# A change to a kernel

A Trainium2 kernel in raw Bass. Each change is traced through the code before it is run; then its result is given, and at the end why.

## The inputs

From the reference program:

~~~python
kernel_name = 'mk_adj_resnorm_d4_adj_r2_419e8f'
~~~

The reference program's inputs, by name, type and shape:

~~~text
x: float32 [64, 128, 256]
adj: float32 [64, 128, 128]
nodemask: bool [64, 128]
L0_gnn_W_qkv: float32 [256, 1536]
L0_gnn_W_out: float32 [512, 256]
L0_gnn_b_out: float32 [256]
L1_gnn_W1: float32 [512, 256]
L1_gnn_b1: float32 [512]
L1_gnn_gamma: float32 [512]
L1_gnn_beta: float32 [512]
L1_gnn_W2: float32 [256, 512]
L1_gnn_b2: float32 [256]
L2_gnn_Wv: float32 [256, 256]
L2_gnn_bv: float32 [256]
L2_gnn_aw: float32 [512, 1]
L2_gnn_ab: float32 [1]
L2_gnn_Wk: float32 [3, 256, 256]
L2_gnn_bk: float32 [3, 256]
L3_gnn_W: float32 [256, 512]
~~~

## The kernel

This version passes the check below. Parts that the changes do not touch are left out, as marked.

~~~python
from contextlib import ExitStack
import concourse.bass as bass
from concourse import mybir
F32 = mybir.dt.float32
F32R = mybir.dt.float32r
BF16 = mybir.dt.bfloat16
U8 = mybir.dt.uint8
ALU = mybir.AluOpType
ACT = mybir.ActivationFunctionType
AX_X = mybir.AxisListType.X
AX_XY = mybir.AxisListType.XY
P = 128
HEADS = 8
DH = 64
MIX = 0.33
LN_EPS = 1e-5
DEG_EPS = 1e-6
DEN_EPS = 1e-12
TINY = 1.2e-38
SLOPE = 0.2
BIG = float(2.0 ** 100)
def gnn_stack_kernel(nc, x, adj, nodemask, W_qkv, W_out, b_out, W1, b1, gamma, beta, W2, b2,
                     Wv, bv, aw, ab, Wk, bk, W3, out):
    NG, N, D = x.shape
    G = 2
    ITERS = NG // G
    DC = D // P
    INNER = HEADS * DH
    IC = INNER // P
    DHID = W1.shape[0]
    HC = DHID // P
    QKB = 2 * INNER // P
    SCALE = float(DH) ** -0.5
    VX = DH + 1
    assert N == P and D == 256 and DHID == 512 and INNER == 512 and QKB == 8
    ctx = ExitStack()
    with ctx:
        free = nc.sbuf_bytes_remaining - 64
        arena = ctx.enter_context(nc.sbuf_tensor("arena", [P, free // 4], F32))
        arena_base = (nc.sbuf_base - free + 31) // 32 * 32
        place = [arena_base]
        def at(name, shape, dt=F32, keep=True):
            size = 1
            for n in shape[1:]:
                size *= n
            size *= {F32: 4, F32R: 4, BF16: 2, U8: 1}[dt]
            t = nc.alloc_sbuf_tensor_at(name, shape, dt, offset=place[0])
            place[0] += (size + 31) // 32 * 32
            assert place[0] <= arena_base + free - 32, (name, place[0])
            return t
        def pair(name, shape):
            return at(name + "_hi", shape, F32R), at(name + "_lo", shape, F32R)
# ... lines 53 to 85 left out
        HT = at("HT", [P, G, P])
        BHT = at("BHT", [P, G, P])
        DHn = at("DHn", [P, G, P])
        DHT = at("DHT", [P, G, P])
        AT = at("AT", [P, G, P])
# ... lines 91 to 166 left out
        PS = ctx.enter_context(nc.psum_tensor("PS", [P, 8, 512], F32))
        bA, bB, bD, bC, bE, bP, bQ, bR = range(8)
        def sem(name):
            return ctx.enter_context(nc.semaphore(name))
# ... lines 171 to 214 left out
        DVE_FSTEPS, DVE_BSTEPS, POOL_FSTEPS, POOL_BSTEPS = 7 + 3 * G, 4 + 9 * G, 1 + G, 2 + 4 * G
        class Steps:
            def __init__(self, eng, counter, i, per_group):
                self.eng, self.counter, self.i, self.per_group, self.n = eng, counter, i, per_group, 0
            def count(self, ins):
                self.n += 1
                ins.then_inc(self.counter, 1)
                return self.n
            def wait(self, n):
                self.eng.wait_ge(self.counter, self.i * self.per_group + n)
            def done(self, ins):
                self.wait(self.count(ins))
# ... lines 227 to 235 left out
        FIRST_FROM_PSUM = len(splits)
# ... lines 237 to 241 left out
        FIRST_FROM_SBUF = len(splits)
# ... lines 243 to 246 left out
        FIRST_DERIVED = len(splits)
# ... lines 248 to 255 left out
        N_SPLITS = len(splits)
        N_COPIES = 4
        N_SMALL = 3
# ... lines 259 to 262 left out
        def set_up_done(eng):
            eng.wait_ge(set_hi, N_SPLITS)
            eng.wait_ge(set_lo, N_SPLITS - (FIRST_DERIVED - FIRST_FROM_SBUF))
            eng.wait_ge(set_pool_lo, FIRST_DERIVED - FIRST_FROM_SBUF)
            eng.wait_ge(set_copy, N_COPIES)
            eng.wait_ge(set_small, N_SMALL)
            eng.wait_ge(pool_const, 13)
            eng.wait_ge(ld_vec, 16 * 3)
        dve_past, pool_past = sem("dve_past"), sem("pool_past")
        def settle(eng):
            eng.sem_inc(dve_past if eng is nc.vector else pool_past, 1)
# ... lines 274 to 281 left out
            def load_group(i):
                sp.dma_start(adj_in[:], ag[:, bass.ds(i * G, G), :]).then_inc(a_in, 16)
                sp.dma_start(xin[:], xg[:, bass.ds(i * G, G), :]).then_inc(x_in, 16)
                sp.dma_start(mask_bc8[:], mask_rows[bass.ds(i, 1), :].rearrange("a n -> (a n)").partition_broadcast(P))\
                    .then_inc(m_in, 16)
# ... lines 287 to 294 left out
            def used(i):
                sp.wait_ge(pe_adjT, i + 1)
                sp.wait_ge(pe_xT0, i + 1)
                sp.wait_ge(dve_deg, i + 1)
                sp.wait_ge(dve_DH, i * G + G)
                sp.wait_ge(pool_resid0, i + 1)
                sp.wait_ge(act_mbc, i + 1)
                sp.wait_ge(act_mrow, i * 2 + 2)
            def store_group(j):
                sp.wait_ge(pool_out, j * G + G)
                sp.dma_start(og[:, bass.ds(j * G, G), :], xout[:]).then_inc(y_out, 16)
# ... lines 306 to 315 left out
        def _(pe):
            def mm3(dst, lhs, rhs, start=True, stop=True):
                pe.matmul(dst, lhs[0], rhs[0], start=start, stop=False)
                pe.matmul(dst, lhs[0], rhs[1], start=False, stop=False)
                return pe.matmul(dst, lhs[1], rhs[0], start=False, stop=stop)
            def both(t, *index):
                return t[0][index], t[1][index]
            A = slice(None)
            def set_up():
# ... lines 325 to 351 left out
                pe.wait_ge(set_lo, FIRST_FROM_SBUF)
                group(None, None, 0)
                pe.wait_ge(ld_wout, 16)
                for c in range(DC):
# ... lines 356 to 365 left out
                pe.transpose(PS[:, bB, 0:NG], maskf[:], ident[0:NG, 0:NG]).then_inc(set_pe, 1)
            def adjT_(i, j):
                pe.wait_ge(a_in, i * 16 + 16)
                if j is not None:
                    pe.wait_ge(dve_o2, j * G + 1)
                for g in range(G):
                    last = pe.transpose(PS[:, bA, g * P:(g + 1) * P], adj_in[:, g, :], ident[:])
                last.then_inc(pe_adjT, 1)
            def xT0_(i):
                pe.wait_ge(x_in, i * 16 + 16)
                pe.wait_ge(dve_O, i * G)
                for c in range(DC):
                    for g in range(G):
                        last = pe.transpose(PS[:, bE, (c * G + g) * P:(c * G + g + 1) * P],
                                            xin[:, g, c * P:(c + 1) * P], ident[:])
                last.then_inc(pe_xT0, 1)
            def qk_(i, k):
                bank = (bC, bD)[k % 2]
                if k == 0:
                    pe.wait_ge(act_xT0, i + 1)
                    pe.wait_ge(dve_xT0, i + 1)
                    pe.wait_ge(dve_O, i * G)
                if k == 1:
                    pe.wait_ge(dve_y0, i * G)
                if k >= 2:
                    pe.wait_ge(act_qk, i * 4 + k - 1)
                for m in range(2 * k, 2 * k + 2):
                    t, h = m // 4, 2 * (m % 4)
                    for c in range(DC):
                        last = mm3(PS[:, bank, (m % 2) * G * P:(m % 2 + 1) * G * P],
                                   both(wqk, A, c, t, slice(h, h + 2)), both(xT0, A, c),
                                   start=(c == 0), stop=(c == DC - 1))
                last.then_inc(pe_qk, 1)
            def D_(i):
                pe.wait_ge(act_adjT, i + 1)
                pe.wait_ge(dve_ax, i * G)
                pe.wait_ge(dve_HT, i + 1)
                pe.wait_ge(dve_wone, i + 1)
                for g in range(G):
                    last = pe.matmul(PS[:, bA, 2 * g:2 * g + 2], HT[:, g, :], wone[:, g, :], start=True, stop=True)
                last.then_inc(pe_D, 1)
            def v_(i, g):
                bv_, bo_ = ((bB, bD), (bE, bC))[g]
                for c in range(DC):
                    last = mm3(PS[:, bv_, :], both(xT0, A, c, g), both(wvo, A, c, slice(0, INNER)),
                               start=(c == 0), stop=(c == DC - 1))
                last.then_inc(pe_v, 1)
                pe.wait_ge(act_qk, i * 4 + 4)
                for c in range(DC):
                    last = mm3(PS[:, bo_, 0:D], both(xT0, A, c, g), both(wvo, A, c, slice(INNER, INNER + D)),
                               start=(c == 0), stop=(c == DC - 1))
                last.then_inc(pe_vo, 1)
            def DHT_(i):
                pe.wait_ge(dve_DH, i * G + G)
                for g in range(G):
                    last = pe.transpose(PS[:, bA, g * P:(g + 1) * P], DHn[:, g, :], ident[:])
                last.then_inc(pe_DHT, 1)
            def AT_(i):
                pe.wait_ge(act_DHT, i + 1)
                pe.wait_ge(pool_BHT, i * G + G)
                for g in range(G):
                    last = pe.matmul(PS[:, bA, g * P:(g + 1) * P], BHT[:, g, :], DHT[:, g, :], start=True, stop=True)
                last.then_inc(pe_AT, 1)
# ... lines 429 to 447 left out
            def PT_(i, t):
                pe.wait_ge(act_exp, i * G + t + 1)
                for h in range(HEADS):
                    last = pe.transpose(PS[:, (bB, bD)[h // 4], (h % 4) * P:(h % 4 + 1) * P], prob[:, t, h, :],
                                        ident[:])
                last.then_inc(pe_PT, 1)
            def PV_(i, t):
                if t == 0:
                    pe.wait_ge(dve_sub, i * G + G)
                    pe.wait_ge(act_v, i * G + G)
                pe.wait_ge(act_PT, i * G + t + 1)
                for slot in range(HEADS):
                    h = 2 * (slot % 4) + slot // 4
                    last = pe.matmul(PS[:, (bC, bE)[h // 4], (h % 4) * VX:(h % 4 + 1) * VX], probT[:, slot, :],
                                     vext[:, t, h, :], start=True, stop=True)
                last.then_inc(pe_PV, 1)
            def OT_(i, t, j):
                pe.wait_ge(dve_O, i * G + t + 1)
                if t == 0 and j is not None:
                    pe.wait_ge(act_E, j * 2 * G + 2 * G)
                for k in range(IC):
                    last = pe.transpose(PS[:, bP, k * P:(k + 1) * P], osb[:, 2 * k:2 * k + 2, :], ident[:])
                last.then_inc(pe_OT, 1)
            def W_(i, t):
                pe.wait_ge(act_OT, i * G + t + 1)
                pe.wait_ge(dve_OT, i * G + t + 1)
                if t == 0:
                    pe.wait_ge(pool_gT, i + 1)
                dst = PS[:, (bB, bD)[t], 0:D]
                for k in range(IC):
                    mm3(dst, both(oT, A, t, k), both(wout, A, k), start=(k == 0), stop=False)
                mm3(dst, both(gT, A, t), both(vo, A, t), start=False, stop=True).then_inc(pe_y0, 1)
            def ax_(j, g, n):
                if g == 1 and n is not None:
                    pe.wait_ge(act_adjT, n + 1)
                pe.wait_ge(dve_x1, j * G + g + 1)
                pe.wait_ge(act_AT, j + 1)
                for c in range(DC):
                    last = pe.matmul(PS[:, (bP, bA)[g], c * P:(c + 1) * P], x1[:, g, c * P:(c + 1) * P], AT[:, g, :],
                                     start=True, stop=True)
                last.then_inc(pe_ax, 1)
            def h_(j, g):
                pe.wait_ge(act_ax, j * G + g + 1)
                pe.wait_ge(dve_ax, j * G + g + 1)
                for c in range(DC):
                    last = mm3(PS[:, (bR, bP)[g], :], both(axT, A, g, c), both(w1t, A, c),
                               start=(c == 0), stop=(c == DC - 1))
                last.then_inc(pe_h, 1)
            def hT_(j, g):
                pe.wait_ge(dve_hn, j * G + g + 1)
                if g == 0:
                    pe.wait_ge(dve_o3, j * G)
                for k in range(HC):
                    last = pe.matmul(PS[:, (bQ, bR)[g], k * P:(k + 1) * P], hid[:, g, k * P:(k + 1) * P], AT[:, g, :],
                                     start=True, stop=True)
                last.then_inc(pe_hT, 1)
            def y1_(j, g):
                pe.wait_ge(act_hT, j * G + g + 1)
                pe.wait_ge(dve_hT, j * G + g + 1)
                for k in range(HC):
                    last = mm3(PS[:, (bP, bQ)[g], 0:D], both(hT, A, g, k), both(w2t, A, k),
                               start=(k == 0), stop=(k == HC - 1))
                last.then_inc(pe_y1, 1)
            def xT2_(j):
                pe.wait_ge(dve_x2, j * G + G)
                for c in range(DC):
                    for g in range(G):
                        last = pe.transpose(PS[:, bR, (c * G + g) * P:(c * G + g + 1) * P],
                                            x2[:, g, c * P:(c + 1) * P], ident[:])
                last.then_inc(pe_xT2, 1)
            def xT3_(j, g):
                pe.wait_ge(dve_x3, j * G + g + 1)
                for c in range(DC):
                    last = pe.transpose(PS[:, (bQ, bR)[g], c * P:(c + 1) * P], x3[:, g, c * P:(c + 1) * P], ident[:])
                last.then_inc(pe_xT3, 1)
            def Z_(j, g, i):
                if g == 0:
                    pe.wait_ge(act_xT2, j + 1)
                    pe.wait_ge(dve_xT2, j + 1)
                elif i is not None:
                    pe.wait_ge(act_AT, i + 1)
                for c in range(DC):
                    last = mm3(PS[:, (bP, bR)[g], :], both(xT2, A, c, g), both(wk01, A, c),
                               start=(c == 0), stop=(c == DC - 1))
                last.then_inc(pe_Z01, 1)
                for c in range(DC):
                    last = mm3(PS[:, (bQ, bA)[g], 0:D + 2], both(xT2, A, c, g), both(wk2, A, c),
                               start=(c == 0), stop=(c == DC - 1))
                last.then_inc(pe_Z2, 1)
            def si_(j):
                pe.wait_ge(act_Z01, j * G + 1)
                for c in range(DC):
                    last = mm3(PS[:, bP, 0:G * P], both(wi, A, c), both(xT2, A, c), start=(c == 0), stop=(c == DC - 1))
                last.then_inc(pe_si, 1)
            def T1_(j, g):
                pe.wait_ge(dve_al, j * G + g + 1)
                pe.wait_ge(act_Z2, j * G + g + 1)
                pe.wait_ge(dve_Z2, j * G + g + 1)
                pe.wait_ge(act_Z01, j * G + g + 1)
                mm3(PS[:, (bQ, bR)[g], 0:D + 2], both(alT, A, g), both(z2, A, g)).then_inc(pe_T1, 1)
            def T2_(j, g):
                pe.wait_ge(act_Y, j * G + g + 1)
                pe.wait_ge((dve_Yl, pool_Yl)[g], j + 1)
                mm3(PS[:, (bA, bQ)[g], 0:D], both(alT, A, g), both(yT, A, g)).then_inc(pe_T2, 1)
            def Z3_(j, g):
                pe.wait_ge(act_xT3, j * G + g + 1)
                pe.wait_ge(dve_xT3, j * G + g + 1)
                for c in range(DC):
                    last = mm3(PS[:, (bP, bA)[g], :], both(xT2, A, c, g), both(w3t, A, c),
                               start=(c == 0), stop=(c == DC - 1))
                last.then_inc(pe_Z3, 1)
            def T3_(j, g):
                pe.wait_ge(pool_aT, j + 1)
                pe.wait_ge(act_za, j * G + g + 1)
                pe.wait_ge(act_zb, j * G + g + 1)
                pe.wait_ge(dve_zb, j * G + g + 1)
                mm3(PS[:, (bQ, bE)[g], 0:D], both(aT, A, g), both(zb, A, g)).then_inc(pe_T3, 1)
            def group(i, j, n):
                F, B, L = i is not None, j is not None, n is not None
                if F:
                    qk_(i, 2)
                if B:
                    h_(j, 0)
                    h_(j, 1)
                if F:
                    qk_(i, 3)
                    D_(i)
                    v_(i, 0)
                if B:
                    hT_(j, 0)
                    hT_(j, 1)
                if F:
                    DHT_(i)
                    v_(i, 1)
                if B:
                    y1_(j, 0)
                    y1_(j, 1)
                if F:
                    AT_(i)
                    S_(i, 0)
                if B:
                    xT2_(j)
                if F:
                    S_(i, 1)
                if B:
                    Z_(j, 0, i)
                if F:
                    PT_(i, 0)
                if B:
                    Z_(j, 1, i)
                    si_(j)
                if F:
                    PV_(i, 0)
                    PT_(i, 1)
                if B:
                    T1_(j, 0)
                    T1_(j, 1)
                if F:
                    OT_(i, 0, j)
                    PV_(i, 1)
                if B:
                    T2_(j, 0)
                    T2_(j, 1)
                if F:
                    OT_(i, 1, j)
                    W_(i, 0)
                if L:
                    xT0_(n)
                if F:
                    W_(i, 1)
                if L:
                    adjT_(n, j)
                if B:
                    xT3_(j, 0)
                    xT3_(j, 1)
                if L:
                    qk_(n, 0)
                if B:
                    Z3_(j, 0)
                    Z3_(j, 1)
                    T3_(j, 0)
                if F:
                    ax_(i, 0, n)
                if L:
                    qk_(n, 1)
                if B:
                    T3_(j, 1)
                if F:
                    ax_(i, 1, n)
            set_up()
            set_up_done(pe)
            group(0, None, 1)
            group(1, 0, 2)
            with pe.Fori(1, ITERS - 2) as j:
                group(j + 1, j, j + 2)
            group(ITERS - 1, ITERS - 2, None)
            group(None, ITERS - 1, None)
        @block.scalar
        def _(act):
            act.dma_start(mask8[:], nodemask).then_inc(ld_mask, 16)
            act.dma_start(beta_c[:], beta.rearrange("(k p) -> p k", p=P), allow_slow_non_contiguous=True).then_inc(ld_gb, 16)
            act.dma_start(gamma_c[:], gamma.rearrange("(k p) -> p k", p=P), allow_slow_non_contiguous=True).then_inc(ld_gb, 16)
            act.dma_start(wv2_raw[:], Wv.rearrange("(c p) n -> p c n", p=P)).then_inc(ld_wv, 16)
            copy = ACT.Copy
            def set_up():
                def move(dst, src, n):
                    act.wait_ge(set_pe, n)
                    act.activation(dst, src, copy).then_inc(set_copy, 1)
                for n, (src, hi, lo, factor, (ready, value)) in enumerate(splits):
                    if n == FIRST_FROM_PSUM:
                        move(wvT[:].rearrange("p (b k) d -> p b (k d)", b=2), PS[:, bA:bA + 2, :], SET_WVT)
                        move(w2T_raw[:].rearrange("p (b k) d -> p b (k d)", b=2), PS[:, bQ:bQ + 2, :], SET_W2T)
                    if n == FIRST_FROM_SBUF:
                        group(None, None, 0)
                    act.wait_ge(ready, value)
                    if factor is None:
                        act.activation(hi, src, copy).then_inc(set_hi, 1)
                    else:
                        act.wait_ge(ld_gb, 32)
                        act.activation(hi, src, copy, scale=factor).then_inc(set_hi, 1)
                move(bw_bc[:], PS[:, bR, 0:D], SET_BW)
                move(mask33[:], PS[:, bB, 0:NG], SET_MASK)
            def adjT_(i):
                act.wait_ge(pe_adjT, i + 1)
                act.wait_ge(act_adjTb, i)
                act.activation(adjT[:].rearrange("p g n -> p (g n)"), PS[:, bA, 0:G * P], copy).then_inc(act_adjT, 1)
            def xT0_(i):
                act.wait_ge(pe_xT0, i + 1)
                act.activation(xT0[0][:].rearrange("p c g n -> p (c g n)"), PS[:, bE, :], copy).then_inc(act_xT0, 1)
            def gate_(i):
                act.wait_ge(act_adjT, i + 1)
                act.wait_ge(pool_gT, i)
                act.activation(gate[:], adjT[:], ACT.Exp, scale=-1.0).then_inc(act_gate, 1)
            def mask_(i):
                act.wait_ge(m_in, i * 16 + 16)
                act.wait_ge(pe_S, i * G)
                act.wait_ge(pool_gate, i)
                for dst, a in ((mrow_l, 0), (mrow_r, 2)):
                    act.activation(dst[:].rearrange("p g n -> p (g n)"), mask_bc8[:], ACT.Identity,
                                   bias=mask_ab[:, a + 1:a + 2], scale=mask_ab[:, a:a + 1]).then_inc(act_mrow, 1)
                act.activation(mbc[:], mask_bc8[:], copy).then_inc(act_mbc, 1)
            def gT_(i):
                act.wait_ge(pool_gate, i + 1)
                act.activation(gT[0][:], gate[:], copy).then_inc(act_gT, 1)
            def carry(i):
                act.wait_ge(dve_al, i * G)
                act.wait_ge(pool_aT, i)
                act.activation(adjTb[:], adjT[:], copy).then_inc(act_adjTb, 1)
            def qk_(i, k):
                act.wait_ge(pe_qk, i * 4 + k + 1)
                act.activation(qk[:, 2 * k:2 * k + 2].rearrange("p m g n -> p (m g n)"),
                               PS[:, (bC, bD)[k % 2], :], copy).then_inc(act_qk, 1)
            def v_(i, g):
                bv_, bo_ = ((bB, bD), (bE, bC))[g]
                act.wait_ge(pe_v, i * G + g + 1)
                act.activation(vext[:, g, :, 0:DH], PS[:, bv_, :].rearrange("p (h d) -> p h d", h=HEADS), copy)\
                    .then_inc(act_v, 1)
                act.wait_ge(pe_vo, i * G + g + 1)
                act.wait_ge(dve_m33, i + 1)
                act.activation(vo[0][:, g, :], PS[:, bo_, 0:D], copy, scale=m33[:, g:g + 1]).then_inc(act_vo, 1)
            def DHT_(i):
                act.wait_ge(pe_DHT, i + 1)
                act.activation(DHT[:].rearrange("p g n -> p (g n)"), PS[:, bA, 0:G * P], copy).then_inc(act_DHT, 1)
            def AT_(i):
                act.wait_ge(pe_AT, i + 1)
                act.activation(AT[:].rearrange("p g n -> p (g n)"), PS[:, bA, 0:G * P], copy).then_inc(act_AT, 1)
            def exp_(i, t):
                act.wait_ge(dve_sub, i * G + t + 1)
                act.activation(prob[:, t], prob[:, t], ACT.Exp, scale=SCALE).then_inc(act_exp, 1)
            def PT_(i, t):
                act.wait_ge(pe_PT, i * G + t + 1)
                act.activation(probT[:].rearrange("p (b k) n -> p b (k n)", b=2), PS[:, bB:bD + 1, :], copy)\
                    .then_inc(act_PT, 1)
            def OT_(i, t):
                act.wait_ge(pe_OT, i * G + t + 1)
                act.activation(oT[0][:, t].rearrange("p k n -> p (k n)"), PS[:, bP, :], copy).then_inc(act_OT, 1)
            def u_(j, g):
                act.wait_ge(dve_Dn, j + 1)
                act.activation(resid[:, g], bw_bc[:], copy, scale=rA[:, g:g + 1]).then_inc(act_u, 1)
            def x1_(j, g):
                act.wait_ge(dve_x1, j * G + g + 1)
                act.activation(x1_twice[:, g], x1[:, g], copy, scale=2.0).then_inc(act_x1, 1)
            def aT_(j):
                act.wait_ge(pe_T3, j * G)
                act.wait_ge(act_adjTb, j + 1)
                act.activation(aT[0][:], adjTb[:], copy).then_inc(act_aT, 1)
            def ax_(j, g):
                act.wait_ge(pe_ax, j * G + g + 1)
                act.activation(axT[0][:, g].rearrange("p c n -> p (c n)"), PS[:, (bP, bA)[g], 0:D], copy)\
                    .then_inc(act_ax, 1)
            def relu_(j, g):
                act.wait_ge(dve_hb, j * G + g + 1)
                act.activation(hid[:, g], hid[:, g], ACT.Relu).then_inc(act_relu, 1)
            def hT_(j, g):
                act.wait_ge(pe_hT, j * G + g + 1)
                act.activation(hT[0][:, g].rearrange("p k n -> p (k n)"), PS[:, (bQ, bR)[g], :], copy)\
                    .then_inc(act_hT, 1)
            def xT2_(j):
                act.wait_ge(pe_xT2, j + 1)
                act.activation(xT2[0][:].rearrange("p c g n -> p (c g n)"), PS[:, bR, :], copy).then_inc(act_xT2, 1)
            def xT3_(j, g):
                act.wait_ge(pe_xT3, j * G + g + 1)
                act.activation(xT2[0][:, :, g, :], PS[:, (bQ, bR)[g], 0:D].rearrange("p (c n) -> p c n", c=DC), copy)\
                    .then_inc(act_xT3, 1)
            def Z01_(j, g):
                act.wait_ge(pe_Z01, j * G + g + 1)
                act.activation(z01[:, g].rearrange("p t d -> p (t d)"), PS[:, (bP, bR)[g], :], copy)\
                    .then_inc(act_Z01, 1)
            def Z2_(j, g):
                act.wait_ge(pe_Z2, j * G + g + 1)
                act.wait_ge(dve_sj, j * G + g + 1)
                act.activation(z2[0][:, g, 0:D], PS[:, (bQ, bA)[g], 0:D], copy).then_inc(act_Z2, 1)
            def E_(j, g):
                act.wait_ge(pe_si, j + 1)
                act.wait_ge(dve_sj, j * G + g + 1)
                src = PS[:, bP, g * P:(g + 1) * P]
                act.activation(e1[:, g], src, ACT.Exp, bias=sj[:, g, 0:1]).then_inc(act_E, 1)
                act.activation(e2[:, g], src, ACT.Exp, bias=sj[:, g, 1:2], scale=SLOPE).then_inc(act_E, 1)
            def al_(j, g):
                act.wait_ge(dve_alw, j * G + g + 1)
                act.activation(alT[0][:, g], al[:, g], copy).then_inc(act_al, 1)
            def Y_(j, g):
                act.wait_ge(dve_Y, j * G + g + 1)
                act.activation(yT[0][:, g], yv[:, g], copy).then_inc(act_Y, 1)
            def Z3_(j, g):
                act.wait_ge(pe_Z3, j * G + g + 1)
                act.activation(zb[0][:, g], PS[:, (bP, bA)[g], D:2 * D], copy).then_inc(act_zb, 1)
                act.activation(za[:, g], PS[:, (bP, bA)[g], 0:D], copy).then_inc(act_za, 1)
            def group(i, j, n):
                F, B, L = i is not None, j is not None, n is not None
                if F:
                    gate_(i)
                if B:
                    u_(j, 0)
                    u_(j, 1)
                if F:
                    qk_(i, 2)
                    mask_(i)
                if B:
                    relu_(j, 0)
                    relu_(j, 1)
                if F:
                    qk_(i, 3)
                    v_(i, 0)
                if B:
                    aT_(j)
                    hT_(j, 0)
                if F:
                    DHT_(i)
                if B:
                    hT_(j, 1)
                if F:
                    v_(i, 1)
                    AT_(i)
                    gT_(i)
                if B:
                    xT2_(j)
                if F:
                    exp_(i, 0)
                if B:
                    Z01_(j, 0)
                    Z2_(j, 0)
                if F:
                    PT_(i, 0)
                    exp_(i, 1)
                if B:
                    E_(j, 0)
                    E_(j, 1)
                    al_(j, 0)
                    Z2_(j, 1)
                    al_(j, 1)
                    Z01_(j, 1)
                if F:
                    PT_(i, 1)
                    OT_(i, 0)
                if B:
                    Y_(j, 0)
                    Y_(j, 1)
                if F:
                    carry(i)
                    OT_(i, 1)
                if L:
                    xT0_(n)
                    adjT_(n)
                if B:
                    xT3_(j, 0)
                    xT3_(j, 1)
                if L:
                    qk_(n, 0)
                if B:
                    Z3_(j, 0)
                    Z3_(j, 1)
                if F:
                    x1_(i, 0)
                    ax_(i, 0)
                if L:
                    qk_(n, 1)
                if F:
                    ax_(i, 1)
                    x1_(i, 1)
            set_up()
            set_up_done(act)
            group(0, None, 1)
            group(1, 0, 2)
            with act.Fori(1, ITERS - 2) as j:
                group(j + 1, j, j + 2)
            group(ITERS - 1, ITERS - 2, None)
            group(None, ITERS - 1, None)
        @block.vector
        def _(dve):
            def f32(t):
                return t.bitcast(F32)
            def set_up():
                dve.wait_ge(ld_wqkv, 16)
                dve.tensor_copy(wv_flat[:].rearrange("p c (h d) -> p c h d", h=HEADS), wqkv_raw[:, :, :, 2, :])\
                    .then_inc(set_flat, 1)
                def rows():
                    dve.wait_ge(ld_mask, 16)
                    dve.tensor_scalar(maskf[:], mask8[:], MIX, None, ALU.mult).then_inc(set_maskf, 1)
                    dve.wait_ge(ld_gb, 32)
                    dve.tensor_copy(beta_bc[:], beta_c[:].unsqueeze(2).to_broadcast([P, HC, P])).then_inc(set_beta, 1)
                def gate_vectors():
                    dve.wait_ge(set_prod, 2)
                    dve.tensor_reduce(wji[:], prod[:], AX_X, ALU.add).then_inc(set_wji, 1)
                    dve.wait_ge(set_prod, 3)
                    dve.tensor_reduce(bsum[:], bprod[:], AX_XY, ALU.add).then_inc(set_small, 1)
                    dve.wait_ge(set_small, 1)
                    dve.tensor_tensor(gate_c[:], bsum[:], ab_bc[:], ALU.add).then_inc(set_small, 1)
                    dve.tensor_reduce(bk_bc[:], bk_raw[:].rearrange("p k d -> p d k"), AX_X, ALU.add).then_inc(set_small, 1)
                for n, (src, hi, lo, factor, (ready, value)) in enumerate(splits):
                    if n == FIRST_FROM_PSUM:
                        rows()
                    if n == FIRST_DERIVED:
                        group(None, None, 0)
                        gate_vectors()
                    if FIRST_FROM_SBUF <= n < FIRST_DERIVED:
                        continue
                    dve.wait_ge(set_hi, n + 1)
# ... lines 886 to 890 left out
            def low_part(lo, src, hi, hi_ready, value, done):
                dve.wait_ge(hi_ready, value)
                dve.tensor_tensor(lo, src, f32(hi), ALU.subtract).then_inc(done, 1)
            def stats(step, src, n, g, done):
                aggregate(step, step.count(dve.bn_stats(st[:, n, g], src)), n, g, done)
            def aggregate(step, counted, n, g, done):
                step.wait(counted)
                settle(dve)
                dve.bn_aggr(mv[:, n, g], st[:, n, g]).then_inc(done, 1)
            def normalise(dst, src, n, g, scale_ready, value, done):
                dve.wait_ge(scale_ready, value)
                dve.tensor_scalar(dst, src, mv[:, n, g, 0:1], rs[:, n, g, 1:2], ALU.subtract, ALU.mult)\
                    .then_inc(done, 1)
            def front(i):
                step = Steps(dve, dve_fstep, i, DVE_FSTEPS)
                counted = {}
                def xT0_():
                    low_part(xT0[1][:].rearrange("p c g n -> p (c g n)"), PS[:, bE, :],
                             xT0[0][:].rearrange("p c g n -> p (c g n)"), act_xT0, i + 1, dve_xT0)
                def incidence():
                    dve.wait_ge(act_adjT, i + 1)
                    dve.tensor_scalar(HT[:], adjT[:], 0.0, None, ALU.not_equal).then_inc(dve_HT, 1)
                    dve.tensor_copy(wone[:, :, 0:1], adjT[:, :, 0:1]).then_inc(dve_wone, 1)
                    dve.tensor_copy(m33[:], mask33[:, bass.ds(i * G, G)]).then_inc(dve_m33, 1)
                def counts():
                    dve.wait_ge(dve_HT, i + 1)
                    step.done(dve.tensor_reduce(cnt[:], HT[:], AX_X, ALU.add))
                    step.done(dve.tensor_scalar(cnt[:], cnt[:], 1.0, None, ALU.max))
                    dve.reciprocal(Be[:], cnt[:]).then_inc(dve_Be, 1)
                    dve.wait_ge(a_in, i * 16 + 16)
                    dve.tensor_reduce(degf[:], adj_in[:], AX_X, ALU.add).then_inc(dve_deg, 1)
# ... lines 922 to 934 left out
                def vo_(g):
                    dve.wait_ge(act_vo, i * G + g + 1)
                    dve.scalar_tensor_tensor(vo[1][:, g], PS[:, (bD, bC)[g], 0:D], m33[:, g:g + 1], f32(vo[0][:, g]),
                                             ALU.mult, ALU.subtract).then_inc(dve_vo, 1)
                def scores(t):
                    dve.wait_ge(pe_S, i * G + t + 1)
                    return (PS[:, bB:bD + 1, :], PS[:, bC:bE + 1, :])[t].rearrange("p b (h n) -> p b h n", n=P)
                def max_(t):
                    s = scores(t)
                    step.done(dve.tensor_reduce(m8[:, t].rearrange("p (b h) -> p b h", b=2), s, AX_X, ALU.max))
                def sub_(t):
                    s = scores(t)
                    m = m8[:, t].rearrange("p (b h) -> p b h", b=2).unsqueeze(3).to_broadcast([P, 2, HEADS // 2, P])
                    dve.tensor_tensor(prob[:, t].rearrange("p (b h) n -> p b h n", b=2), s, m, ALU.subtract)\
                        .then_inc(dve_sub, 1)
                def heads(t):
                    dve.wait_ge(pe_PV, i * G + t + 1)
                    return PS[:, bC:bE + 1, 0:HEADS // 2 * VX].rearrange("p b (h d) -> p b h d", d=VX)
                def rl_(t):
                    counted[t] = step.count(dve.reciprocal(rl[:, t], heads(t)[:, :, :, DH]))
                def O_(t):
                    o = heads(t)
                    step.wait(counted[t])
                    dve.tensor_tensor(osb[:].rearrange("p (b h) d -> p b h d", b=2), o[:, :, :, 0:DH],
                                      rl[:, t].unsqueeze(3).to_broadcast([P, 2, HEADS // 2, DH]), ALU.mult)\
                        .then_inc(dve_O, 1)
                def OT_(t):
                    low_part(oT[1][:, t].rearrange("p k n -> p (k n)"), PS[:, bP, :],
                             oT[0][:, t].rearrange("p k n -> p (k n)"), act_OT, i * G + t + 1, dve_OT)
                def y0_(t):
                    dve.wait_ge(pe_y0, i * G + t + 1)
                    dve.wait_ge(pool_resid0, i + 1)
                    dve.tensor_tensor(ys0[:, t], PS[:, (bB, bD)[t], 0:D], ys0[:, t], ALU.add).then_inc(dve_y0, 1)
                def bn0_(t):
                    dve.wait_ge(dve_y0, i * G + t + 1)
                    counted[t] = step.count(dve.bn_stats(st[:, NORM0, t], ys0[:, t]))
                def mv0_(t):
                    aggregate(step, counted[t], NORM0, t, dve_mv0)
                def x1_(t):
                    normalise(x1[:, t], ys0[:, t], NORM0, t, pool_rs0, i * G + t + 1, dve_x1)
                return step, xT0_, incidence, counts, Dn_, vo_, max_, sub_, rl_, O_, OT_, y0_, bn0_, mv0_, x1_
            def back(j):
                step = Steps(dve, dve_bstep, j, DVE_BSTEPS)
                counted = {}
                def ax_(g):
                    low_part(axT[1][:, g].rearrange("p c n -> p (c n)"), PS[:, (bP, bA)[g], 0:D],
                             axT[0][:, g].rearrange("p c n -> p (c n)"), act_ax, j * G + g + 1, dve_ax)
                def hb_(g):
                    dve.wait_ge(pe_h, j * G + g + 1)
                    dve.tensor_tensor(hid[:, g], PS[:, (bR, bP)[g], :], b1_bc[:], ALU.add).then_inc(dve_hb, 1)
                def hstats_(g):
                    dve.wait_ge(act_relu, j * G + g + 1)
                    stats(step, hid[:, g], NORMH, g, dve_mvh)
                def hn_(g):
                    normalise(hid[:, g], hid[:, g], NORMH, g, pool_rsh, j * G + g + 1, dve_hn)
                def hT_(g):
                    low_part(hT[1][:, g].rearrange("p k n -> p (k n)"), PS[:, (bQ, bR)[g], :],
                             hT[0][:, g].rearrange("p k n -> p (k n)"), act_hT, j * G + g + 1, dve_hT)
                def y1_(g):
                    dve.wait_ge(pe_y1, j * G + g + 1)
                    dve.wait_ge(pool_resid1, j * G + g + 1)
                    dve.wait_ge(pool_out, j * G)
                    step.done(dve.tensor_tensor(ysb[:, g], PS[:, (bP, bQ)[g], 0:D], resid[:, g], ALU.add))
                    stats(step, ysb[:, g], NORM1, g, dve_mv1)
                def x2_(g):
                    normalise(x2[:, g], ysb[:, g], NORM1, g, pool_rs1, j + 1, dve_x2)
                def xT2_():
                    low_part(xT2[1][:].rearrange("p c g n -> p (c g n)"), PS[:, bR, :],
                             xT2[0][:].rearrange("p c g n -> p (c g n)"), act_xT2, j + 1, dve_xT2)
                def xT3_(g):
                    low_part(xT2[1][:, :, g, :], PS[:, (bQ, bR)[g], 0:D].rearrange("p (c n) -> p c n", c=DC),
                             xT2[0][:, :, g, :], act_xT3, j * G + g + 1, dve_xT3)
                def Z_(g):
                    s = PS[:, (bQ, bA)[g], D:D + 1]
                    dve.wait_ge(pe_Z2, j * G + g + 1)
                    step.done(dve.tensor_tensor(sj[:, g, 0:1], s, gate_c[:], ALU.add))
                    dve.tensor_scalar(sj[:, g, 1:2], sj[:, g, 0:1], SLOPE, None, ALU.mult).then_inc(dve_sj, 1)
                def z2_(g):
                    low_part(z2[1][:, g, 0:D], PS[:, (bQ, bA)[g], 0:D], z2[0][:, g, 0:D], act_Z2, j * G + g + 1,
                             dve_Z2)
                def gmax_(g):
                    dve.wait_ge(act_E, j * 2 * G + 2 * g + 2)
                    counted[g] = step.count(dve.tensor_tensor(al[:, g], e1[:, g], e2[:, g], ALU.max))
                def al_(g):
                    step.wait(counted[g])
                    dve.wait_ge(act_adjTb, j + 1)
                    dve.tensor_tensor(al[:, g], al[:, g], adjTb[:, g], ALU.mult).then_inc(dve_alw, 1)
                def all_(g):
                    dve.wait_ge(act_al, j * G + g + 1)
                    dve.wait_ge(dve_alw, j * G + g + 1)
                    dve.tensor_tensor(alT[1][:, g], al[:, g], f32(alT[0][:, g]), ALU.subtract).then_inc(dve_al, 1)
                def den_():
                    dve.wait_ge(pe_T1, j * G + G)
                    step.done(dve.tensor_scalar(den[:], PS[:, bQ:bR + 1, D], DEN_EPS, None, ALU.add))
                    step.done(dve.reciprocal(rden[:], den[:]))
                def Y_(g):
                    dve.wait_ge(act_Z01, j * G + g + 1)
                    b = (bQ, bR)[g]
                    dve.scalar_tensor_tensor(yv[:, g], PS[:, b, 0:D], rden[:, g:g + 1], z01[:, g, 1], ALU.mult,
                                             ALU.add)\
                        .then_inc(dve_Y, 1)
                def Yl_():
                    low_part(yT[1][:, 0], yv[:, 0], yT[0][:, 0], act_Y, j * G + 1, dve_Yl)
                def o2_(g):
                    dve.wait_ge(pe_T2, j * G + g + 1)
                    dve.wait_ge(pool_z0, j * G + g + 1)
                    dve.scalar_tensor_tensor(ysb[:, g], PS[:, (bA, bQ)[g], 0:D], rden[:, g:g + 1], z01[:, g, 0],
                                             ALU.mult, ALU.add).then_inc(dve_o2, 1)
                def y2_(g):
                    dve.wait_ge(dve_o2, j * G + g + 1)
                    counted[g] = step.count(
                        dve.scalar_tensor_tensor(ysb[:, g], ysb[:, g], 0.0, x2[:, g], ALU.max, ALU.add))
                def bn2_(g):
                    step.wait(counted[g])
                    counted[g] = step.count(dve.bn_stats(st[:, NORM2, g], ysb[:, g]))
                def mv2_(g):
                    aggregate(step, counted[g], NORM2, g, dve_mv2)
                def x3_(g):
                    normalise(x3[:, g], ysb[:, g], NORM2, g, pool_rs2, j + 1, dve_x3)
                def deg_():
                    step.done(dve.tensor_scalar(degb[:], degf[:], DEG_EPS, None, ALU.max))
                    step.done(dve.reciprocal(degb[:], degb[:]))
                def zb_(g):
                    dve.wait_ge(act_za, j * G + g + 1)
                    low_part(zb[1][:, g], PS[:, (bP, bA)[g], D:2 * D], zb[0][:, g], act_zb, j * G + g + 1, dve_zb)
                def o3_(g):
                    dve.wait_ge(pe_T3, j * G + g + 1)
                    dve.scalar_tensor_tensor(ysb[:, g], PS[:, (bQ, bE)[g], 0:D], degb[:, g:g + 1], za[:, g],
                                             ALU.mult, ALU.add).then_inc(dve_o3, 1)
                    dve.wait_ge(dve_o3, j * G + g + 1)
                    step.done(dve.scalar_tensor_tensor(ysb[:, g], ysb[:, g], 0.0, x3[:, g], ALU.max, ALU.add))
                    stats(step, ysb[:, g], NORM3, g, dve_mv3)
                return (step, ax_, hb_, hstats_, hn_, hT_, y1_, x2_, xT2_, xT3_, Z_, z2_, gmax_, al_, all_, den_, Y_, Yl_, o2_, y2_, bn2_, mv2_, x3_, deg_, zb_,
                        o3_)
            def group(i, j, n):
                F, B, L = i is not None, j is not None, n is not None
# ... lines 1071 to 1184 left out
            set_up_done(dve)
            group(0, None, 1)
            group(1, 0, 2)
            with dve.Fori(1, ITERS - 2) as j:
                group(j + 1, j, j + 2)
            group(ITERS - 1, ITERS - 2, None)
            group(None, ITERS - 1, None)
        @block.gpsimd
        def _(pool):
            def set_up():
# ... lines 1195 to 1229 left out
                for n, (src, hi, lo, factor, (ready, value)) in enumerate(splits):
                    if FIRST_FROM_SBUF <= n < FIRST_DERIVED:
                        pool.wait_ge(set_hi, n + 1)
                        pool.wait_ge(ready, value)
                        pool.tensor_tensor(lo, src, hi.bitcast(F32), ALU.subtract).then_inc(set_pool_lo, 1)
            def scale(step, n, g, ready, value, graphs=1):
                pool.wait_ge(ready, value)
                gs = slice(g, g + graphs)
                step.done(pool.tensor_tensor(rs[:, n, gs, 0], mv[:, n, gs, 1], eps_c[:].to_broadcast([P, graphs]),
                                             ALU.add))
                return pool.tensor_tensor(rs[:, n, gs, 1], rs[:, n, gs, 0], mhalf[:].to_broadcast([P, graphs]),
                                          ALU.pow)
            def front(i):
                step = Steps(pool, pool_fstep, i, POOL_FSTEPS)
                def operator():
                    pool.wait_ge(dve_Be, i + 1)
                    settle(pool)
                    for g in range(G):
                        pool.tensor_scalar(BHT[:, g], HT[:, g], Be[:, g:g + 1], None, ALU.mult)\
                            .then_inc(pool_BHT, 1)
                def resid_():
                    pool.wait_ge(x_in, i * 16 + 16)
                    pool.tensor_tensor(ys0[:], xin[:], bout_bc[:].unsqueeze(1).to_broadcast([P, G, D]), ALU.add)\
                        .then_inc(pool_resid0, 1)
                def gate_():
                    pool.wait_ge(act_gate, i + 1)
                    pool.wait_ge(act_mbc, i + 1)
                    flat = gate[:].rearrange("p g n -> p (g n)")
                    step.done(pool.tensor_tensor(gate[:], gate[:], adjT[:], ALU.add))
                    pool.tensor_tensor(flat, flat, mbc[:], ALU.mult).then_inc(pool_gate, 1)
                def gT_():
                    pool.wait_ge(act_gT, i + 1)
                    pool.tensor_tensor(gT[1][:], gate[:], gT[0][:].bitcast(F32), ALU.subtract).then_inc(pool_gT, 1)
                def rs0_(t):
                    scale(step, NORM0, t, dve_mv0, i * G + t + 1).then_inc(pool_rs0, 1)
# ... lines 1265 to 1267 left out
                def resid_(g):
                    pool.wait_ge(act_u, j * G + g + 1)
                    step.done(pool.tensor_tensor(resid[:, g], resid[:, g], b2_bc[:], ALU.add))
                    pool.wait_ge(act_x1, j * G + g + 1)
                    pool.tensor_tensor(resid[:, g], resid[:, g], x1_twice[:, g], ALU.add).then_inc(pool_resid1, 1)
                def rsh_(g):
                    scale(step, NORMH, g, dve_mvh, j * G + g + 1).then_inc(pool_rsh, 1)
                def rs1_():
                    scale(step, NORM1, 0, dve_mv1, j * G + G, G).then_inc(pool_rs1, 1)
                def rs2_():
                    scale(step, NORM2, 0, dve_mv2, j * G + G, G).then_inc(pool_rs2, 1)
                def out_(g):
                    step.done(scale(step, NORM3, g, dve_mv3, j * G + g + 1))
                    if g == 0:
                        pool.wait_ge(y_out, j * 16)
                    settle(pool)
                    pool.tensor_scalar(xout[:, g], ysb[:, g], mv[:, NORM3, g, 0:1], rs[:, NORM3, g, 1:2],
                                       ALU.subtract, ALU.mult).then_inc(pool_out, 1)
                def aT_():
                    pool.wait_ge(act_aT, j + 1)
                    pool.tensor_tensor(aT[1][:], adjTb[:], aT[0][:].bitcast(F32), ALU.subtract).then_inc(pool_aT, 1)
                def z0_(g):
                    pool.wait_ge(act_Z01, j * G + g + 1)
                    pool.tensor_tensor(z01[:, g, 0], z01[:, g, 0], bk_bc[:], ALU.add).then_inc(pool_z0, 1)
                def Yl_():
                    pool.wait_ge(act_Y, j * G + 2)
                    pool.tensor_tensor(yT[1][:, 1], yv[:, 1], yT[0][:, 1].bitcast(F32), ALU.subtract)\
                        .then_inc(pool_Yl, 1)
                return step, resid_, rsh_, rs1_, rs2_, out_, aT_, z0_, Yl_
            def group(i, j, n):
                F, B = i is not None, j is not None
                if F:
                    fstep, operator, fresid_, gate_, gT_, rs0_ = front(i)
                if B:
                    bstep, resid_, rsh_, rs1_, rs2_, out_, aT_, z0_, Yl_ = back(j)
                if B:
                    rsh_(0)
                    rsh_(1)
                    resid_(0)
                    resid_(1)
                if F:
                    operator()
                    gate_()
                if B:
                    rs1_()
                if F:
                    gT_()
                    fresid_()
                if B:
                    aT_()
                    z0_(0)
                    z0_(1)
                    Yl_()
                    rs2_()
                if F:
                    rs0_(0)
                    rs0_(1)
                if B:
                    out_(0)
                    out_(1)
                if F:
                    assert fstep.n == POOL_FSTEPS, fstep.n
                if B:
                    assert bstep.n == POOL_BSTEPS, bstep.n
            set_up()
            set_up_done(pool)
            group(0, None, 1)
            group(1, 0, 2)
            with pool.Fori(1, ITERS - 2) as j:
                group(j + 1, j, j + 2)
            group(ITERS - 1, ITERS - 2, None)
            group(None, ITERS - 1, None)
_INS = ['x', 'adj', 'nodemask', 'L0_gnn_W_qkv', 'L0_gnn_W_out', 'L0_gnn_b_out', 'L1_gnn_W1', 'L1_gnn_b1',
        'L1_gnn_gamma', 'L1_gnn_beta', 'L1_gnn_W2', 'L1_gnn_b2', 'L2_gnn_Wv', 'L2_gnn_bv', 'L2_gnn_aw', 'L2_gnn_ab',
        'L2_gnn_Wk', 'L2_gnn_bk', 'L3_gnn_W']
def kernel(**inputs):
# ... lines 1344 to 1349 left out
    for name in _INS:
# ... lines 1351 to 1354 left out
        args.append(nc.dram_tensor(f"in_{name}_dram", a.shape, _mybir.dt.from_np(a.dtype), kind="ExternalInput").ap())
    shape = tuple(inputs["x"].shape)
    args.append(nc.dram_tensor("out_0_dram", shape, _mybir.dt.float32, kind="ExternalOutput").ap())
# ... lines 1358 to 1361 left out
~~~

## The check

Each version is built for the chip and then run in the instruction-level simulator with its race detector on. The run must end, and the outputs must be finite and agree with the reference within bounds. A version can fail by a data race, a semaphore race, a deadlock, NaN or inf, wrong values, a read of memory that it has not written, or a refusal by the build. The simulator fills memory that was never written with NaN and refuses most reads of bytes that still belong to an earlier tile. The race detector takes semaphore waits and drains, with what follows from them, as order. Queue order serves between TensorE's matmuls and transposes, except in the row-tile case below; on another engine it does not order a compute instruction's write after an earlier compute instruction's read, whatever the distance. It also counts as data races, when nothing orders them, two engines on one PSUM bank and 32-partition quadrant, reads included; two matmuls from different row tiles of one tiling mode into one bank and quadrant; and two Pool instructions in which different Q7 cores both read or both write the same 16 partitions, the cores being counted from each operand's start partition. A wait on an engine's compute instruction covers its earlier compute instructions. Most reads of SBUF or PSUM bytes last written under another tensor's name are refused, padding included.

## Change 1, to the kernel above

~~~diff
--- before.py
+++ after.py
@@ -658,7 +658,11 @@
                         move(wvT[:].rearrange("p (b k) d -> p b (k d)", b=2), PS[:, bA:bA + 2, :], SET_WVT)
                         move(w2T_raw[:].rearrange("p (b k) d -> p b (k d)", b=2), PS[:, bQ:bQ + 2, :], SET_W2T)
                     if n == FIRST_FROM_SBUF:
-                        group(None, None, 0)
+                        xT0_(0)
+                        adjT_(0)
+                    if n == FIRST_DERIVED:
+                        qk_(0, 0)
+                        qk_(0, 1)
                     act.wait_ge(ready, value)
                     if factor is None:
                         act.activation(hi, src, copy).then_inc(set_hi, 1)
~~~

### Trace

1. The diff has one hunk, in Activation's `set_up` split loop.
   - At `n == FIRST_FROM_SBUF`, `group(None, None, 0)` becomes `xT0_(0)` and `adjT_(0)`. These touch banks bE and bA, buffers `xT0[0]` and `adjT`, and semaphores `act_xT0` and `act_adjT`.
   - At `n == FIRST_DERIVED`, the new calls are `qk_(0, 0)` and `qk_(0, 1)`. These touch banks bC and bD, `qk[:, 0:2]`, `qk[:, 2:4]` and `act_qk`.

2. Is any work lost or doubled? With F and B false and L true, Activation's `group` runs `xT0_(n)`, `adjT_(n)`, `qk_(n, 0)`, `qk_(n, 1)`, with n = 0. The new code makes the same four calls in the same order. Each runs once, provided index FIRST_DERIVED occurs in the loop. Vector's loop hangs its own `group(None, None, 0)` and `gate_vectors()` on that index, so it must occur. Totals stay at `act_xT0` 1, `act_adjT` 1, `act_qk` 2.

3. Can the new order form a cycle?
   - TensorE waits `set_lo >= FIRST_FROM_SBUF`, then transposes x into bE and adj into bA. Activation copies both first, as before.
   - TensorE's `qk_(0, 0)` waits `act_xT0 >= 1`, `dve_xT0 >= 1` and `dve_O >= 0`.
   - Vector skips the middle range with `continue`, reaches FIRST_DERIVED and subtracts from bE after `act_xT0 >= 1`. It needs `set_hi` only for earlier splits, and Activation issued those already.
   - TensorE therefore produces `pe_qk` 1 and 2 without the moved copies: `qk_(0, 1)` waits only `dve_y0 >= 0`.

4. Could a middle split wait on something that itself waits for `act_qk`? Activation now executes `act.wait_ge(ready, value)` for FIRST_FROM_SBUF to FIRST_DERIVED-1 before the qk copies. The ready pairs are left out. The name says their sources lie in SBUF, and the middle range precedes the derived products. Pool's low parts wait `set_hi >= n + 1` and the same ready pair, and those can now come earlier. No printed line ties such a source to `act_qk`. The left-out lines could, but nothing shown points there.

5. Could a derived split starve? If TensorE's left-out set-up waits `act_qk >= 2` before making derived products, Activation still copies both qk banks before the first derived ready wait. If it instead waits on middle splits through `set_hi` or `set_pool_lo`, the `set_hi` increments precede the copies on Activation, and Pool's low parts wait for those and the ready pair, not for the copies. Both forms progress.

6. Does any write lose an ordering that came through `set_hi`? Formerly a middle `set_hi` increment followed both qk copies, so a wait on it also covered the reads of bC and bD. Now it does not. The place to look is TensorE after its group, where set-up writes products with c in `range(DC)`. The printed destinations from the consumers are bR for `bw_bc` and bB for the mask; neither is bC or bD. The destinations of the other derived products are in the left-out lines 356 to 365. A write to bC or bD guarded only by a middle `set_hi` or `set_pool_lo` would now race. That remains a residual risk, not a finding.

7. Does steady-state work see the copies? TensorE's `set_up_done` waits `set_hi >= N_SPLITS`. The last derived increment comes after `qk_(0, 1)` on Activation, so it covers both reads. Then `qk_(0, 2)` waits `act_qk >= 1` for bC, and `qk_(0, 3)` waits `act_qk >= 2` for bD. The numbers match `i * 4 + k - 1`. `v_(0, 0)` writes its second product to bD only after `act_qk >= 4`.

8. Are the `qk` bytes safe? They are written later, still by Activation under the same name. `qk_(0, 2)` and `qk_(0, 3)` follow into other slices. The early `adjT` write stays where it was, and `gate_(0)` still waits `act_adjT >= 1`. A set-up temporary overlapping `qk` would have had to be dead earlier in the old order, so a later write does not tighten that condition.

9. Are the operands legal? The same activation instructions read PSUM and write SBUF, and the Trainium skill's ScalarE page permits either placement. The moved copies read one bank each, 512 fp32 values, after the matching `pe_qk`.

10. Weighing: no cycle, count error or stale read follows from the printed lines. The riskiest new access is the later Activation read of bC and bD beside TensorE's left-out set-up products. Later reuse is closed by `act_qk` in `qk_` and by the final `set_hi`. The forecast is a pass, with a data race as the remaining possibility.

Verdict before the run: it passes the check (chance of passing: 77 in 100).

### Result

The version passed the check.

## Why change 1 passed

A near version deadlocked:

~~~text
DeadlockException: Deadlock detected!
simulate(): machine quiescent with 47 timeline(s) still parked — deadlock:
  core 0 I-1958: parked on SemWait { wait: SyncWait { sync_type: semaphore, id: 133, ant_name: Some("pe_vo"), wait_mode: sem_ge_imm, wait_value: Some(1), wait_reg: None }, receive_overhead_ns: 4 }
  core 0 I-202: parked on SemWait { wait: SyncWait { sync_type: semaphore, id: 169, ant_name: Some("dve_deg"), wait_mode: sem_ge_imm, wait_value: Some(1), wait_reg: None }, receive_overhead_ns: 0 }
[cut]
~~~

From that version to this one:

~~~diff
--- before.py
+++ after.py
@@ -663,4 +663,5 @@
                     if n == FIRST_DERIVED:
                         qk_(0, 0)
+                        qk_(0, 1)
                     act.wait_ge(ready, value)
                     if factor is None:
~~~

The easiest break is a lost or misplaced `act_qk` increment. The old `group(None, None, 0)` supplied two, through `qk_(n, 0)` and `qk_(n, 1)`. The change supplies them at `FIRST_DERIVED` with `qk_(0, 0)` and `qk_(0, 1)`, each run once.

The rule comes from the code. TensorE's `v_` waits `act_qk, i * 4 + 4` before its second product, which increments `pe_vo`. For group 0 that is 4: two copies from set-up, then `qk_(0, 2)` and `qk_(0, 3)`.

The near version lacks only the set-up `qk_(0, 1)`. TensorE's `qk_(0, 2)` needs 1 and `qk_(0, 3)` needs 2, so both pass and the count stops at 3. `v_(0, 0)` stays at 4 and `pe_vo` stays 0. Activation, inside its own `v_(0, 0)`, is parked on `pe_vo` value 1, as I-1958 shows. I-202 waits on `dve_deg` value 1, the wait in `used(0)`. That wait is likely downstream, since Vector's order in `group` is left out.

The delay itself is harmless in the printed code. TensorE's set-up qk products do not wait for these copies, and reuse of bC and bD is held by `act_qk`. The left-out set-up products on TensorE are not visible, but the passing run reports no race on them.

The trace in hindsight. The forecast was right. Step 2 decided it by counting `act_qk` 2 after set-up, and step 7 tied that count to the waits for 1, 2 and 4. The near version breaks exactly the last of these. 

Steps 4, 5 and 6 rested on left-out lines: the ready pairs and TensorE's set-up products. Step 3 also assumed the order inside Vector's left-out `group`. The result settles these for the simulator: no middle split depends on the moved copies in a cycle, and no set-up write to bC or bD races with them. Chip behaviour was not run.

To carry over. When a grouped set-up call is split and part of it is delayed, count the increments each moved call gives against every cumulative wait of the first group, such as `i * 4 + 4`, and check that no producer needs the delayed copies first.
